# A change to a kernel

A Trainium2 kernel in raw Bass. Each change is traced through the code before it is run; then its result is given, and at the end why.

## The inputs

From the reference program:

~~~python
kernel_name = 'mk_seq_preln_d2_jaxref_r8_1d0784'
~~~

The reference program's inputs, by name, type and shape:

~~~text
L0_attn_x: float32 [2, 1024, 128]
L0_attn_Wq: float32 [128, 128]
L0_attn_Wk: float32 [128, 128]
L0_attn_Wv: float32 [128, 128]
L0_attn_Wo: float32 [128, 128]
L0_attn_W_gamma: float32 [16]
L0_attn_b_gamma: float32 [16]
L0_attn_W_lambda: float32 [16]
L0_attn_b_lambda: float32 [16]
L0_ffn_router_w: float32 [16, 128]
L0_ffn_bias: float32 [16]
L0_ffn_gate_w: float32 [16, 128, 128]
L0_ffn_up_w: float32 [16, 128, 128]
L0_ffn_down_w: float32 [16, 128, 128]
L0_ffn_sh_gate_w: float32 [128, 256]
L0_ffn_sh_up_w: float32 [128, 256]
L0_ffn_sh_down_w: float32 [256, 128]
L1_attn_A: float32 [128, 128]
L1_attn_B: float32 [128, 128]
L1_attn_C: float32 [128, 128]
L1_attn_gamma: float32 [128]
L1_attn_beta: float32 [128]
L1_ffn_q_w: float32 [128, 128]
L1_ffn_q_b: float32 [128]
L1_ffn_k_w: float32 [128, 64]
L1_ffn_k_b: float32 [64]
L1_ffn_v_w: float32 [128, 64]
L1_ffn_v_b: float32 [64]
L1_ffn_o_w: float32 [128, 128]
L1_ffn_o_b: float32 [128]
L1_ffn_router_w: float32 [128, 8]
L1_ffn_router_b: float32 [8]
L1_ffn_w1: float32 [8, 128, 256]
L1_ffn_b1: float32 [8, 256]
L1_ffn_w2: float32 [8, 256, 128]
L1_ffn_b2: float32 [8, 128]
~~~

## The kernel

This version passes the check below. Parts that the changes do not touch are left out, as marked.

~~~python
from contextlib import ExitStack
import concourse.bass as bass
from concourse import mybir
F32 = mybir.dt.float32
I32 = mybir.dt.int32
F16 = mybir.dt.float16
BF16 = mybir.dt.bfloat16
ALU = mybir.AluOpType
ACT = mybir.ActivationFunctionType
AX = mybir.AxisListType.X
B, T, D = 2, 1024, 128
P = 128
NT = B * T // P
TB = T // P
CH = 512
# ... lines 16 to 22 stand in the diff
HG = 4
NHG = H3 // HG
LN_EPS = 1e-5
ZSCALE = 64.0
RSQRT_SEED = float(0x5F3759DF)
class Chain:
    def __init__(self, eng, sem, base=0):
        self.eng, self.sem, self.base, self.n = eng, sem, base, 0
    def __call__(self, ins):
        self.n += 1
        ins.then_inc(self.sem, 1)
        self.eng.wait_ge(self.sem, self.base + self.n)
        return ins
# ... lines 36 to 40 left out
        link(nc.vector.scalar_tensor_tensor(out=t, in0=x, scalar=-0.5, in1=t, op0=ALU.mult, op1=ALU.mult))
        link(nc.vector.scalar_tensor_tensor(out=y, in0=t, scalar=1.5, in1=y, op0=ALU.add, op1=ALU.mult))
def ln_moments(nc, link, stats, small):
    mean, rstd, dif, cv = (small[:, k, :] for k in range(4))
    nc.vector.tensor_tensor(dif, stats[:, :, 1], stats[:, :, 4], ALU.subtract)
    nc.vector.tensor_tensor(mean, stats[:, :, 1], stats[:, :, 4], ALU.add)
    link(nc.vector.tensor_tensor(cv, stats[:, :, 2], stats[:, :, 5], ALU.add))
    nc.vector.tensor_scalar(mean, mean, 0.5, None, ALU.mult)
    nc.vector.tensor_scalar(cv, cv, 1.0 / D, LN_EPS, ALU.mult, ALU.add)
    link(nc.vector.tensor_tensor(dif, dif, dif, ALU.mult))
    link(nc.vector.scalar_tensor_tensor(out=cv, in0=dif, scalar=0.25, in1=cv, op0=ALU.mult, op1=ALU.add))
    rsqrt(nc, link, rstd, cv, dif)
def layer_norm(nc, link, dst, src, stats, small, done, n=NT):
    for i in range(n):
        ins = nc.vector.bn_stats(stats[:, i, :], src[:, i, :])
    link(ins)
    ln_moments(nc, link, stats, small)
# ... lines 58 to 63 stand in the diff
        def sb(name, shape, dt=F32):
            return ctx.enter_context(nc.sbuf_tensor(name, shape, dt))
        def sem(name):
            return ctx.enter_context(nc.semaphore(name))
        banks = ctx.enter_context(nc.psum_tensor("banks", [P, 8, 512], F32))
        ps = [banks[:, i, :] for i in range(8)]
        m = {
            "x": sb("x", [P, NT, D]), "xn": sb("xn", [P, NT, D]), "xT": sb("xT", [P, B * T]),
            "stats": sb("stats", [P, NT, 6]), "small": sb("small", [P, 4, NT]),
            "ident": sb("ident", [P, P]), "banks": banks,
        }
# ... lines 75 to 86 stand in the diff
        stored = sem("stored")
        with nc.Block() as block:
            @block.sync
            def _(sp):
                o = out.rearrange("b (i p) d -> p (b i) d", p=P)
                for c in range(NC):
                    sp.dma_start(o[:, 4 * c:4 * c + 4, :], m["x"][:, 4 * c:4 * c + 4, :]).then_inc(stored, 16)
                sp.wait_ge(stored, 16 * NC)
def scoped(nc, own):
    def sb(name, shape, dt=F32):
        return own.enter_context(nc.sbuf_tensor(name, shape, dt))
    def sem(name):
        return own.enter_context(nc.semaphore(name))
    return sb, sem
def gated_recurrence(nc, own, a, m, g, ps):
    sb, sem = scoped(nc, own)
    x, xn, xT, stats, small, ident = (m[k] for k in ("x", "xn", "xT", "stats", "small", "ident"))
# ... lines 104 to 106 left out
    par = sb("par", [P, 4, H1])
# ... lines 108 to 117 left out
    S = sb("S", [P, 2, T])
    qS = sb("qS", [P, 2, T])
    ld_w, ld_p, ld_o = sem("a_ld_w"), sem("a_ld_p"), sem("a_ld_o")
    dve, xn_done, xT_ps, xT_done = sem("a_dve"), sem("a_xn"), sem("a_xT_ps"), sem("a_xT")
    rep, proj, proj_out, kt_ps, ksq_done, s_done = (sem("a_" + n) for n in
                                                     ("rep", "proj", "proj_out", "kt", "ksq", "s"))
    z_done, th_done, gate_done, exp_ps, rho_out, u_done = (sem("a_" + n) for n in
                                                          ("z", "th", "gate", "exp", "rho", "u"))
    rho_spread, g_spread = sem("a_rho_spread"), sem("a_g_spread")
    k_ps, w_done, S_done, qS_done, o_ps = (sem("a_" + n) for n in ("kps", "w", "S", "qS", "o"))
    def spread(gate):
        return gate.rearrange("p i (h o) -> p (i h) o", o=1).broadcast_to([P, NT * H1, DK])
    with nc.Block() as block:
        @block.sync
        def _(sp):
            xin = a["x"].rearrange("b (i p) d -> p (b i) d", p=P)
            for c in range(NC):
                sp.dma_start(x[:, 4 * c:4 * c + 4, :], xin[:, 4 * c:4 * c + 4, :]).then_inc(g["ld_x"][c], 16)
# ... lines 136 to 182 left out
        def _(pe):
# ... lines 184 to 200 left out
            for c in range(NC):
# ... lines 202 to 207 left out
                for k in range(2):
                    for i in range(4):
                        mm = nc.tensor.transpose(ps[2 * (c % 2) + k][:, P * i:P * i + P],
# ... lines 211 to 217 left out
            def key_column(n):
                if n >= 2:
                    pe.wait_ge(w_done, n - 1)
                for h in range(2):
                    c = T * (n // DK) + CH * h
                    mm = nc.tensor.matmul(ps[2 * (n % 2) + h][:], wk_rep[:, n % DK, :], xT[:, c:c + CH],
# ... lines 224 to 226 left out
            for n in range(B * DK):
# ... lines 228 to 231 left out
                for i in range(TB):
                    mm = nc.tensor.matmul(ps[4 + 2 * b + i // 4][:, P * (i % 4):P * (i % 4) + P],
# ... lines 234 to 237 left out
        def _(ve):
# ... lines 239 to 258 left out
            for k in range(2):
                link(nc.vector.tensor_tensor(gat[:, k], s1[:], bc(2 * k), ALU.mult))
                ins = nc.vector.tensor_tensor(gat[:, k], gat[:, k], bc(2 * k + 1), ALU.add)
                if k == 0:
                    link(ins)
            ins.then_inc(z_done, 1)
            ve.wait_ge(th_done, 1)
# ... lines 266 to 272 left out
            for c in range(NC):
                ve.wait_ge(exp_ps, 2 * c + 2)
                cols = slice(CH * c, CH * c + CH)
                nc.vector.tensor_tensor(uT[:, cols], vT[:, cols], ps[2 * (c % 2) + 1][:], ALU.mult).then_inc(u_done, 1)
            ve.wait_ge(u_done, NC)
            ve.wait_ge(rho_out, NC)
            for n in range(B * DK):
                b = n // DK
                ve.wait_ge(k_ps, n + 1)
                for h in range(2):
                    ins = nc.vector.tensor_tensor(w[:, n % 2, CH * h:CH * h + CH],
                                                  uT[:, T * b + CH * h:T * b + CH * h + CH],
                                                  ps[2 * (n % 2) + h][:], ALU.mult)
                ins.then_inc(w_done, 1)
# ... lines 287 to 289 left out
                nc.vector.tensor_tensor_scan(S[:, n % 2, :], rhoE[:, T * b:T * b + T], w[:, n % 2, :], 0.0,
                                             ALU.mult, ALU.add).then_inc(S_done, 1)
            for b in range(B):
                ve.wait_ge(o_ps, DK * (b + 1))
                for h in range(2):
                    i = TB * b + 4 * h
                    xs = x[:, i:i + 4, :].rearrange("p i d -> p (i d)")
                    nc.vector.tensor_tensor(xs, xs, ps[4 + 2 * b + h][:], ALU.add)
def turn_tiles(nc, eng, ps, src, ident, ready, turned, first=0):
    for i in range(first, first + NT):
        eng.wait_ge(ready, i + 1)
        nc.tensor.transpose(ps[i // 4][:, P * (i % 4):P * (i % 4) + P], src[:, i, :], ident[:]).then_inc(turned, 1)
# ... lines 302 to 308 stand in the diff
    low_g = sb("b_low_g", [P, NG, NG])
    sc = sb("b_sc", [P, NT, E0])
    s = sb("b_s", [P, NT, E0])
    gs = sb("b_gs", [P, 6, NT, NG])
# ... lines 313 to 327 stand in the diff
            sp.dma_start(rw[:], a["router0"]).then_inc(ld_c, 16)
            sp.dma_start(bias[:], a["bias0"].rearrange("(o e) -> o e", o=1).broadcast_to([P, E0])).then_inc(ld_c, 16)
            sp.dma_start(low_e[:].rearrange("p i j -> p (i j)"),
# ... lines 331 to 344 stand in the diff
                act.wait_ge(xT_ps, 4 * c + 4)
                nc.scalar.copy(xT[:, CH * c:CH * c + CH], ps[c][:]).then_inc(xT_done, 1)
            act.wait_ge(logit, 1)
# ... lines 348 to 358 stand in the diff
            pe.wait_ge(ld_c, 64)
            pe.wait_ge(xT_done, NC)
            for i in range(NT):
# ... lines 362 to 393 stand in the diff
            nc.vector.memset(tot[:], 0.0).then_inc(hu_done, 2)
            nc.vector.memset(rk[:], 0.0).then_inc(acc_done, 2)
            layer_norm(nc, link, xn, x, stats, small, xn_done)
            ve.wait_ge(esig, 1)
            flat = lambda t: t.rearrange("p i e -> p (i e)")
            link(nc.vector.tensor_scalar(flat(sc[:]), flat(sc[:]), 1.0, None, ALU.add))
            link(nc.vector.reciprocal(flat(sc[:]), flat(sc[:])))
            link(nc.vector.tensor_tensor(s[:], sc[:], bias[:].rearrange("p (o e) -> p o e", o=1).broadcast_to([P, NT, E0]),
# ... lines 402 to 415 left out
            link(nc.vector.tensor_tensor(s_g, s_g, keep_e, ALU.mult))
            link(nc.vector.tensor_scalar(flat(keep), flat(keep), 1.0, None, ALU.subtract))
            link(nc.vector.tensor_tensor(s_g, s_g, keep_e, ALU.add))
            ranks(nc, link, rk[:], s[:], rank, low_e, E0)
            link(nc.vector.tensor_scalar(flat(rk[:]), flat(rk[:]), float(K0), None, ALU.is_lt))
            link(nc.vector.tensor_tensor(sc[:], sc[:], rk[:], ALU.mult))
            link(nc.vector.tensor_reduce(tot[:], sc[:], AX, ALU.add))
# ... lines 423 to 454 stand in the diff
    other = val.rearrange("p t (o j) -> p t o j", o=1).broadcast_to([P, NT, n, n])
    own = val.rearrange("p t (i o) -> p t i o", o=1).broadcast_to([P, NT, n, n])
    lower = low[:].rearrange("p (o i) j -> p o (i j)", o=1).broadcast_to([P, NT, n * n])
    nc.vector.tensor_tensor(gt, other, own, ALU.is_gt)
    link(nc.vector.tensor_tensor(eq, other, own, ALU.is_equal))
    link(nc.vector.tensor_tensor(scratch[:, 1, :, 0:n * n], scratch[:, 1, :, 0:n * n], lower, ALU.mult))
    link(nc.vector.tensor_tensor(gt, gt, eq, ALU.add))
    link(nc.vector.tensor_reduce(out, gt, AX, ALU.add))
# ... lines 463 to 470 stand in the diff
    gb = sb("c_gb", [P, 2, D])
    h1 = sb("c_h1", [P, RING, B], F16)
# ... lines 473 to 557 stand in the diff
            link(ins)
            ln_moments(nc, link, stats, small)
            for i in range(NT):
                ins = nc.vector.tensor_scalar(xn[:, i, :], ps[i // 4][:, P * (i % 4):P * (i % 4) + P],
                                              small[:, 0, i:i + 1], small[:, 1, i:i + 1], ALU.subtract, ALU.mult)
            link(ins)
            whole = lambda k: gb[:, k, :].rearrange("p (o e) -> p o e", o=1).broadcast_to([P, NT, D])
# ... lines 565 to 567 left out
def attention_experts(nc, own, a, m, g, ps):
    sb, sem = scoped(nc, own)
# ... lines 570 to 576 left out
GROUPS = B * NHG
UNITS = HG * TB
AHEAD = 4
PIECES = 4
PIECE = T // PIECES
TURN_AT = 6
MAX_AT = UNITS - 2
READ = 2 * PIECES
# ... lines 585 to 593 left out
def attention(nc, own, a, m, g, ps, mla):
    sb, sem = scoped(nc, own)
    x, xn, xT, stats, small, ident = (m[k] for k in ("x", "xn", "xT", "stats", "small", "ident"))
# ... lines 597 to 621 left out
    ld_c, dve, xn_done, xT_ps, xT_done = (sem("d_" + n) for n in ("ldc", "dve", "xn", "xT_ps", "xT"))
    qk_ps, qk_done, split, v_ps, v_done, hs_in = (sem("d_" + n) for n in ("qk_ps", "qk", "split", "v_ps", "v", "hs"))
    r_ps, r_out, km_done, qh_done, vs_done = (sem("d_" + n) for n in ("r_ps", "r_out", "km", "qh", "vs"))
    s_ps, s_max, m_done, qm_ps, qm_out = (sem("d_" + n) for n in ("s_ps", "smax", "m", "qm_ps", "qm_out"))
    e_ps, e_done, pv, ot_done, ot_ps, ao_done = (sem("d_" + n) for n in ("e_ps", "e", "pv", "ot", "ot_ps", "ao"))
# ... lines 627 to 640 left out
    with nc.Block() as block:
# ... lines 642 to 701 left out
        def _(pool):
# ... lines 703 to 705 left out
            nc.gpsimd.tensor_tensor(x[:], x[:], xn[:], ALU.add).then_inc(hs_in, 1)
            def one_head_rows(dst, side, n, done):
                for hh in range(HG):
                    src = rows[:, side, bass.ds(n, 1), :].rearrange("p o t -> p (o t)")
                    nc.gpsimd.tensor_tensor(dst[:, hh, :], src, col[:, 3 + hh:4 + hh].broadcast_to([P, T]), ALU.mult).then_inc(done, 1)
# ... lines 711 to 713 left out
            pool.wait_ge(ld_c, LOADS)
# ... lines 715 to 718 left out
            pool.wait_ge(v_done, B)
            pool.wait_ge(vs_done, 1)
            values_of(0, 0)
            def group(n, k, more):
                if more:
                    pool.wait_ge(s_ps, n * (2 * UNITS) + 2 * UNITS)
                    one_head_rows(qh[:, k], 0, n + 2, qh_done)
                pool.wait_ge(e_ps, n * UNITS + 1)
                one_head_rows(km[:, 1 - k], 1, n + 1, km_done)
                pool.wait_ge(pv, n * (TB * PIECES) + (READ + 1))
# ... lines 729 to 735 left out
        def _(pe):
            turn_tiles(nc, pe, ps, xn, ident, xn_done, xT_ps)
            pe.wait_ge(ld_c, LOADS)
            for c in range(NC):
                pe.wait_ge(xT_done, c + 1)
                nc.tensor.matmul(ps[4 + c][:], wqk[:], xT[:, CH * c:CH * c + CH], start=True, stop=True).then_inc(qk_ps, 1)
# ... lines 742 to 745 left out
            def spread(i):
                n, side, h = SPREADS[i]
                c = (n // NHG) * T + CH * h
                if i >= 6:
                    pe.wait_ge(r_out, i - 5)
                for k in range(PARTS):
                    if i < 4:
                        pe.wait_ge(split, PARTS * (c // CH) + k + 1)
# ... lines 754 to 774 stand in the diff
                for h in range(2):
                    nc.tensor.matmul(ps[h][:], idb[:], rows[:, 0, bass.ds(n, 1), CH * h:CH * h + CH].rearrange("p o t -> p (o t)"),
                                     start=True, stop=False, skip_group_check=True)
                    for i in range(4):
                        st = 4 * h + i
                        mm = nc.tensor.matmul(ps[h][:, P * i:P * i + P], mrow[:, st].rearrange("p h c -> p (h c)"), idb[:],
                                              start=False, stop=True, skip_group_check=True)
                    mm.then_inc(qm_ps, 1)
            def weights(n, k, u):
                tt, hh = u // HG, u % HG
                if not isinstance(n, int) or n or u >= 2:
                    pe.wait_ge(e_done, n * UNITS + (u - 1))
                for h in range(2):
                    mm = nc.tensor.matmul(ps[2 + 2 * (u % 2) + h][:], km[:, k, hh, P * tt:P * tt + P],
                                          qm[:, k, CH * h:CH * h + CH], start=True, stop=True)
                mm.then_inc(e_ps, 1)
            def values(n, k, v):
                tt, piece = v // PIECES, v % PIECES
                if piece == 0:
                    pe.wait_ge(e_done, n * UNITS + HG * (tt + 1))
                c = PIECE * piece
                for hh in range(HG):
                    mm = nc.tensor.matmul(ps[6 + c // CH][32 * hh:32 * hh + 32, c % CH:c % CH + PIECE], vs[:, k, tt, hh, :],
# ... lines 798 to 800 left out
                mm.then_inc(pv, 1)
            def turn_outputs(n, seen):
                pe.wait_ge(ot_done, n * 2 + 2)
                pe.wait_ge(s_max, seen)
                for i in range(TB):
                    mm = nc.tensor.transpose(ps[i // 4][:, P * (i % 4):P * (i % 4) + P], ot[:, P * i:P * i + P], ident[:])
                mm.then_inc(ot_ps, 1)
            def group(n, k, before, after):
                seen = lambda u: n * (2 * UNITS) + (2 * UNITS + 2 * (u + AHEAD))
                for u in range(UNITS):
# ... lines 811 to 817 stand in the diff
                        pe.wait_ge(vs_done, n + 2)
                    if u >= PIECES:
# ... lines 820 to 832 stand in the diff
                spread(i)
            pe.wait_ge(qh_done, HG)
            pe.wait_ge(v_done, B)
            done = 4
            for u in range(UNITS):
                scores(0, 0, u)
                while done < len(SPREADS) and done < 4 + (u + 1):
# ... lines 840 to 850 left out
            pe.wait_ge(ao_done, GROUPS - 1)
            turn_outputs(GROUPS - 1, GROUPS * 2 * UNITS)
            pe.wait_ge(ao_done, GROUPS)
            for i in range(NT):
                nc.tensor.transpose(ps[i // 4][0:LAT, P * (i % 4):P * (i % 4) + P], ao[:, i, :], ident[:]).then_inc(aoT_ps, 1)
            for c in range(NC):
                pe.wait_ge(aoT_done, c + 1)
                nc.tensor.matmul(ps[4 + c][:], wo[:], aoT[:, CH * c:CH * c + CH], start=True, stop=True).then_inc(mla_ps, 1)
        @block.vector
        def _(ve):
# ... lines 861 to 863 left out
            for c in range(NC):
# ... lines 865 to 871 left out
                if c == 0:
                    ve.wait_ge(ld_c, LOADS)
                    for b in range(B):
                        ve.wait_ge(v_ps, NT)
                        nc.vector.tensor_tensor(vall[:, NHG * b:NHG * b + NHG].rearrange("p g s h k -> p s g (h k)"),
                                                ps[b][:].rearrange("p (s g e) -> p s g e", s=TB, g=NHG),
                                                vb[:].rearrange("p (o g e) -> p o g e", o=1, g=NHG).broadcast_to([P, TB, NHG, HG * KPH]),
                                                ALU.add).then_inc(v_done, 1)
# ... lines 880 to 931 left out
    sb, sem = scoped(nc, own)
    x, ident = m["x"], m["ident"]
    wt = sb("e_wt", [P, 2, 4, D])
# ... lines 935 to 943 left out
    tot = sb("e_tot", [P, NT])
    combT = sb("e_combT", [E1, B * T])
    act_ = sb("e_act", [P, 2, 2, CH])
    ld_c, ld_w = sem("e_ld_c"), [sem("e_ld_w0"), sem("e_ld_w1")]
    b_cur = sem("e_b_cur")
    dve, logit, arg, ex_done, comb_done = (sem("e_" + n) for n in ("dve", "logit", "arg", "ex", "comb"))
    cT_ps, cT_done, b_ps, h_ps, act_done, y_ps, acc_done = (sem("e_" + n) for n in
                                                           ("cT_ps", "cT", "b_ps", "h", "act", "y", "acc"))
# ... lines 952 to 1006 left out
            def up(k, e, c):
                if k or c >= 2:
                    pe.wait_ge(act_done, e * (2 * NC) + 2 * (c - 1))
                for h in range(2):
                    nc.tensor.matmul(ps[2 * (c % 2) + h][:], wt[:, k, h, :], mla[:, CH * c:CH * c + CH],
                                     start=True, stop=True).then_inc(h_ps, 1)
            def down(k, e, c):
                pe.wait_ge(act_done, e * (2 * NC) + (2 * c + 2))
                pe.wait_ge(acc_done, e * NC + (c + 1))
                for i in range(4):
                    for h in range(2):
                        mm = nc.tensor.matmul(ps[4 + c % 2][:, P * i:P * i + P], act_[:, c % 2, h, P * i:P * i + P],
                                              wt[:, k, 2 + h, :], start=(h == 0), stop=(h == 1))
                mm.then_inc(y_ps, 1)
# ... lines 1021 to 1110 left out
~~~

## The check

Each version is built for the chip and then run in the instruction-level simulator with its race detector on. The run must end, and the outputs must be finite and agree with the reference within bounds. A version can fail by a data race, a semaphore race, a deadlock, NaN or inf, wrong values, a read of memory that it has not written, or a refusal by the build. The simulator fills memory that was never written with NaN and refuses most reads of bytes that still belong to an earlier tile.

## Change 1, to the kernel above

~~~diff
--- before.py
+++ after.py
@@ -16,7 +16,9 @@
 NC = B * T // CH
 H1, DK = 16, 8
 E0, NG, TKG, K0, NSH = 16, 4, 2, 4, 2
-W0 = E0 + NSH
+WR = 4
+SEG = 256
+SEGS = T // SEG
 H3, KPH = 16, 4
 LAT = H3 * KPH
 E1, TOPK = 8, 2
@@ -58,6 +60,9 @@
     for i in range(n):
         nc.vector.tensor_scalar(dst[:, i, :], src[:, i, :], small[:, 0, i:i + 1], small[:, 1, i:i + 1],
                                 ALU.subtract, ALU.mult).then_inc(done, 1)
+def seg_tiles(c):
+    n = SEG // P
+    return [b * TB + c * n + q for b in range(B) for q in range(n)]
 def build(nc, a, out, stage):
     ctx = ExitStack()
     with ctx:
@@ -75,12 +80,15 @@
         g = {"ld_x": [sem(f"ld_x{i}") for i in range(NC)], "ld_id": sem("ld_id")}
         with ExitStack() as own:
             gated_recurrence(nc, own, a, m, g, ps)
-        if stage >= 2:
-            with ExitStack() as own:
-                grouped_experts(nc, own, a, m, g, ps)
-        if stage >= 3:
-            with ExitStack() as own:
-                gelu_recurrence(nc, own, a, m, g, ps)
+        with ExitStack() as both:
+            m["wt"] = both.enter_context(nc.sbuf_tensor("wt", [P, WR, 3, D], F32))
+            m["comb"] = both.enter_context(nc.sbuf_tensor("comb", [P, NT, E0], F32))
+            if stage >= 2:
+                with ExitStack() as own:
+                    grouped_experts(nc, own, a, m, g, ps)
+            if stage >= 3:
+                with ExitStack() as own:
+                    gelu_recurrence(nc, own, a, m, g, ps)
         if stage >= 4:
             with ExitStack() as own:
                 attention_experts(nc, own, a, m, g, ps)
@@ -302,7 +310,8 @@
 def grouped_experts(nc, own, a, m, g, ps):
     sb, sem = scoped(nc, own)
     x, xn, xT, stats, small, ident = (m[k] for k in ("x", "xn", "xT", "stats", "small", "ident"))
-    wt = sb("b_wt", [P, 2, 3, D])
+    wt, comb = m["wt"], m["comb"]
+    wsh = sb("b_wsh", [P, NSH, 3, D])
     rw = sb("b_rw", [P, E0])
     bias = sb("b_bias", [P, E0])
     low_e = sb("b_low_e", [P, E0, E0])
@@ -313,15 +322,15 @@
     rank = sb("b_rank", [P, 2, NT, E0 * E0])
     rk = sb("b_rk", [P, NT, E0])
     tot = sb("b_tot", [P, NT])
-    comb = sb("b_comb", [P, NT, W0])
     th = sb("b_th", [P, 2, CH])
-    act_ = sb("b_act", [P, 4, CH])
-    ld_c, ld_w = sem("b_ld_c"), [sem("b_ld_w0"), sem("b_ld_w1")]
+    act_ = sb("b_act", [P, 2, CH])
+    ld_c, ld_s, ld_w = sem("b_ld_c"), sem("b_ld_s"), [sem(f"b_ld_w{j}") for j in range(WR)]
     dve, xn_done, xT_ps, xT_done = sem("b_dve"), sem("b_xn"), sem("b_xT_ps"), sem("b_xT")
     logit, esig = sem("b_logit"), sem("b_esig")
-    h_ps, u_ps, th_done, hu_done, h_free, y_ps, acc_done = (sem("b_" + n) for n in
-                                                          ("h", "u", "th", "hu", "hfree", "y", "acc"))
+    h_ps, u_ps, th_done, hu_done, y_ps, acc_done = (sem("b_" + n) for n in ("h", "u", "th", "hu", "y", "acc"))
     gtmp = sem("b_gtmp")
+    SHARED = NSH * NC
+    first = xT[:].rearrange("p (b t) -> p b t", b=B)[:, :, 0:SEG]
     with nc.Block() as block:
         @block.sync
         def _(sp):
@@ -331,14 +340,16 @@
                          a["low_e"].rearrange("(o e) -> o e", o=1).broadcast_to([P, E0 * E0])).then_inc(ld_c, 16)
             sp.dma_start(low_g[:].rearrange("p i j -> p (i j)"),
                          a["low_g"].rearrange("(o e) -> o e", o=1).broadcast_to([P, NG * NG])).then_inc(ld_c, 16)
-            w = a["moe0"].rearrange("(f k) r c -> k f r c", k=2)
-            for k in range(2):
-                sp.dma_start(wt[:, k].rearrange("p m c -> p (m c)"), w[k, 0]).then_inc(ld_w[k], 16)
-            with nc.sync.Fori(1, W0 // 2) as f:
-                for k in range(2):
-                    sp.wait_ge(y_ps, f * (2 * NC) + (k - 1) * NC)
-                    sp.dma_start(wt[:, k].rearrange("p m c -> p (m c)"),
-                                 w[k, bass.ds(f, 1)].rearrange("o r c -> r (o c)")).then_inc(ld_w[k], 16)
+            for k in range(NSH):
+                sp.dma_start(wsh[:, k].rearrange("p m c -> p (m c)"), a["moe0"][E0 + k]).then_inc(ld_s, 16)
+            w = a["moe0"][0:E0].rearrange("(f k) r c -> k f r c", k=WR)
+            for j in range(WR):
+                sp.dma_start(wt[:, j].rearrange("p m c -> p (m c)"), w[j, 0]).then_inc(ld_w[j], 16)
+            with nc.sync.Fori(1, E0 // WR) as f:
+                for j in range(WR):
+                    sp.wait_ge(y_ps, f * WR + (SHARED - WR + j + 1))
+                    sp.dma_start(wt[:, j].rearrange("p m c -> p (m c)"),
+                                 w[j, bass.ds(f, 1)].rearrange("o r c -> r (o c)")).then_inc(ld_w[j], 16)
         @block.scalar
         def _(act):
             for c in range(NC):
@@ -348,11 +359,13 @@
             nc.scalar.activation(sc[:].rearrange("p i e -> p (i e)"), ps[4][:, 0:NT * E0], ACT.Exp,
                                  scale=-1.0).then_inc(esig, 1)
             nc.scalar.preload_act_table(ACT.Tanh)
-            with nc.scalar.Fori(0, W0) as e:
-                for c in range(NC):
-                    act.wait_ge(h_ps, e * NC + (c + 1))
-                    act.wait_ge(hu_done, e * NC + (c + 1))
-                    nc.scalar.activation(th[:, c % 2, :], ps[c % 2][:], ACT.Tanh, scale=0.5).then_inc(th_done, 1)
+            def half_tanh(n, k):
+                act.wait_ge(h_ps, n + 1)
+                act.wait_ge(hu_done, n + 1)
+                nc.scalar.activation(th[:, k, :], ps[k][:], ACT.Tanh, scale=0.5).then_inc(th_done, 1)
+            with nc.scalar.Fori(0, (SHARED + E0) // 2) as f:
+                for k in range(2):
+                    half_tanh(f * 2 + k, k)
         @block.tensor
         def _(pe):
             turn_tiles(nc, pe, ps, xn, ident, xn_done, xT_ps)
@@ -362,32 +375,38 @@
                 mm = nc.tensor.matmul(ps[4][:, E0 * i:E0 * i + E0], xT[:, P * i:P * i + P], rw[:], start=True, stop=True)
             mm.then_inc(logit, 1)
             pe.wait_ge(esig, 1)
-            def up(k, e, c):
-                pe.wait_ge(hu_done, e * NC + (c + 1))
-                nc.tensor.matmul(ps[c % 2][:], wt[:, k, 0, :], xT[:, CH * c:CH * c + CH], start=True,
-                                 stop=True).then_inc(h_ps, 1)
-                nc.tensor.matmul(ps[2 + c % 2][:], wt[:, k, 1, :], xT[:, CH * c:CH * c + CH], start=True,
-                                 stop=True).then_inc(u_ps, 1)
-            def down(k, e, c):
-                pe.wait_ge(hu_done, e * NC + (c + 3))
-                pe.wait_ge(acc_done, e * NC + (c + 1))
+            def up(n, k, w, cols):
+                pe.wait_ge(hu_done, n + 1)
+                nc.tensor.matmul(ps[k][:], w[:, 0, :], cols, start=True, stop=True).then_inc(h_ps, 1)
+                nc.tensor.matmul(ps[2 + k][:], w[:, 1, :], cols, start=True, stop=True).then_inc(u_ps, 1)
+            def down(n, k, w):
+                pe.wait_ge(hu_done, n + 3)
+                pe.wait_ge(acc_done, n + 1)
                 for i in range(4):
-                    mm = nc.tensor.matmul(ps[4 + c % 2][:, P * i:P * i + P], act_[:, c, P * i:P * i + P],
-                                          wt[:, k, 2, :], start=True, stop=True)
+                    mm = nc.tensor.matmul(ps[4 + k][:, P * i:P * i + P], act_[:, k, P * i:P * i + P],
+                                          w[:, 2, :], start=True, stop=True)
                 mm.then_inc(y_ps, 1)
-                return mm
-            with nc.tensor.Fori(0, W0 // 2) as f:
-                for k in range(2):
-                    e = f * 2 + k
-                    pe.wait_ge(ld_w[k], f * 16 + 16)
-                    up(k, e, 0)
-                    up(k, e, 1)
-                    down(k, e, 0)
-                    up(k, e, 2)
-                    down(k, e, 1)
-                    up(k, e, 3)
-                    down(k, e, 2)
-                    down(k, e, 3)
+            pe.wait_ge(ld_s, 16 * NSH)
+            for n in range(SHARED):
+                c = n % NC
+                up(n, n % 2, wsh[:, n // NC], xT[:, CH * c:CH * c + CH])
+                if n:
+                    down(n - 1, 1 - n % 2, wsh[:, (n - 1) // NC])
+            pe.wait_ge(ld_w[0], 16)
+            up(SHARED, 0, wt[:, 0], first)
+            down(SHARED - 1, 1, wsh[:, NSH - 1])
+            with nc.tensor.Fori(0, E0 // WR - 1) as f:
+                for j in range(WR):
+                    nxt = (j + 1) % WR
+                    pe.wait_ge(ld_w[nxt], f * 16 + (16 if j + 1 < WR else 32))
+                    up(f * WR + (SHARED + j + 1), (j + 1) % 2, wt[:, nxt], first)
+                    down(f * WR + (SHARED + j), j % 2, wt[:, j])
+            for j in range(WR):
+                n = SHARED + E0 - WR + j
+                if j + 1 < WR:
+                    pe.wait_ge(ld_w[j + 1], 16 * (E0 // WR))
+                    up(n + 1, (j + 1) % 2, wt[:, j + 1], first)
+                down(n, j % 2, wt[:, j])
         @block.vector
         def _(ve):
             link = Chain(ve, dve)
@@ -423,32 +442,39 @@
             link(nc.vector.tensor_scalar(tot[:], tot[:], 1e-20, None, ALU.add))
             link(nc.vector.reciprocal(tot[:], tot[:]))
             link(nc.vector.tensor_scalar(tot[:], tot[:], 1.25, None, ALU.mult))
-            nc.vector.tensor_tensor(comb[:, :, 0:E0], sc[:],
-                                    tot[:].rearrange("p (i o) -> p i o", o=1).broadcast_to([P, NT, E0]), ALU.mult)
-            link(nc.vector.memset(comb[:, :, E0:W0], 0.5))
-            def silu(e, c):
-                ve.wait_ge(th_done, e * NC + (c + 1))
-                nc.vector.scalar_tensor_tensor(out=act_[:, c, :], in0=th[:, c % 2, :], scalar=1.0, in1=ps[c % 2][:],
+            link(nc.vector.tensor_tensor(comb[:], sc[:], tot[:].rearrange("p (i o) -> p i o", o=1).broadcast_to([P, NT, E0]),
+                                         ALU.mult))
+            def silu(n, k):
+                ve.wait_ge(th_done, n + 1)
+                nc.vector.scalar_tensor_tensor(out=act_[:, k, :], in0=th[:, k, :], scalar=1.0, in1=ps[k][:],
                                                op0=ALU.add, op1=ALU.mult).then_inc(gtmp, 1)
-                ve.wait_ge(u_ps, e * NC + (c + 1))
-                ve.wait_ge(gtmp, e * NC + (c + 1))
-                nc.vector.tensor_tensor(act_[:, c, :], act_[:, c, :], ps[2 + c % 2][:], ALU.mult).then_inc(hu_done, 1)
-            def accumulate(e, c):
-                ve.wait_ge(y_ps, e * NC + (c + 1))
-                for i in range(4 * c, 4 * c + 4):
-                    ins = nc.vector.scalar_tensor_tensor(out=x[:, i, :], in0=ps[4 + c % 2][:, P * (i % 4):P * (i % 4) + P],
-                                                         scalar=comb[:, i, bass.ds(e, 1)], in1=x[:, i, :],
-                                                         op0=ALU.mult, op1=ALU.add)
+                ve.wait_ge(u_ps, n + 1)
+                ve.wait_ge(gtmp, n + 1)
+                nc.vector.tensor_tensor(act_[:, k, :], act_[:, k, :], ps[2 + k][:], ALU.mult).then_inc(hu_done, 1)
+            def accumulate(n, k, tiles, weight):
+                ve.wait_ge(y_ps, n + 1)
+                ve.wait_ge(acc_done, n + 2)
+                for q, i in enumerate(tiles):
+                    ins = nc.vector.scalar_tensor_tensor(out=x[:, i, :], in0=ps[4 + k][:, P * q:P * q + P],
+                                                         scalar=weight(i), in1=x[:, i, :], op0=ALU.mult, op1=ALU.add)
                 ins.then_inc(acc_done, 1)
-            with nc.vector.Fori(0, W0) as e:
-                silu(e, 0)
-                silu(e, 1)
-                accumulate(e, 0)
-                silu(e, 2)
-                accumulate(e, 1)
-                silu(e, 3)
-                accumulate(e, 2)
-                accumulate(e, 3)
+            def shared(n):
+                accumulate(n, n % 2, range(4 * (n % NC), 4 * (n % NC) + 4), lambda i: 0.5)
+            def expert(n, k, e):
+                accumulate(n, k, seg_tiles(0), lambda i: comb[:, i, bass.ds(e, 1)])
+            silu(0, 0)
+            for n in range(1, SHARED):
+                silu(n, n % 2)
+                shared(n - 1)
+            silu(SHARED, 0)
+            shared(SHARED - 1)
+            with nc.vector.Fori(0, E0 // 2 - 1) as f:
+                for k in range(2):
+                    silu(f * 2 + (SHARED + 1 + k), 1 - k)
+                    expert(f * 2 + (SHARED + k), k, f * 2 + k)
+            silu(SHARED + E0 - 1, 1)
+            expert(SHARED + E0 - 2, 0, E0 - 2)
+            expert(SHARED + E0 - 1, 1, E0 - 1)
 def ranks(nc, link, out, val, scratch, low, n):
     gt = scratch[:, 0, :, 0:n * n].rearrange("p t (i j) -> p t i j", j=n)
     eq = scratch[:, 1, :, 0:n * n].rearrange("p t (i j) -> p t i j", j=n)
@@ -463,8 +489,12 @@
 def gelu_recurrence(nc, own, a, m, g, ps):
     sb, sem = scoped(nc, own)
     x, xn, xT, stats, small, ident = (m[k] for k in ("x", "xn", "xT", "stats", "small", "ident"))
+    wt, comb = m["wt"], m["comb"]
     HALF = 32
     RING = 2 * HALF
+    SLOT = RING // WR
+    ROUNDS = SEG // RING
+    GATE, TANH, UP, GATED, HIDDEN, DOWN, ADD = 0, 2, 4, 4, 8, 10, 12
     wABC = sb("c_w", [P, 3, D])
     A12 = sb("c_A12", [P, 2, D], F16)
     A1f = sb("c_A1f", [P, D])
@@ -473,85 +503,200 @@
     h2 = sb("c_h2", [P, RING, B], F16)
     hf = sb("c_hf", [P, RING, B])
     hall = sb("c_hall", [P, B, T])
-    ld_w, dve, xn_done, xT_ps, xT_done = (sem("c_" + n) for n in ("ldw", "dve", "xn", "xT_ps", "xT"))
+    xc = sb("c_xc", [P, 4, D])
+    cc = sb("c_cc", [P, 4, E0])
+    nx = sb("c_nx", [P, 4, D])
+    nxT = sb("c_nxT", [P, B, SEG])
+    stats4 = sb("c_stats4", [P, 4, 6])
+    small4 = sb("c_small4", [P, 4, 4])
+    th = sb("c_th", [P, 4, P])
+    hid = sb("c_hid", [P, 4, P])
+    ld_a, ld_w = sem("c_lda"), [sem(f"c_ld_w{j}") for j in range(WR)]
+    dve, nx_done, nxT_ps, nxT_done, xc_in = (sem("c_" + n) for n in ("dve", "nx", "nxT_ps", "nxT", "xc"))
     zero, split, h1_done, hf_done, h2_done, z_ps, kept = (sem("c_" + n) for n in
                                                          ("zero", "split", "h1", "hf", "h2", "z", "kept"))
-    y_ps, nrm, out_done = sem("c_y"), sem("c_nrm"), sem("c_out")
-    xs = xT[:].rearrange("p (b t) -> p t b", b=B)
+    gate_ps, up_ps, down_ps, th_done, gated, hid_done, added = (sem("c_" + n) for n in
+                                                               ("gate", "up", "down", "th", "gated", "hid", "added"))
+    y_ps, nrm = sem("c_y"), sem("c_nrm")
+    xv = x[:].rearrange("p (b c q) d -> p c b q d", b=B, q=SEG // P)
+    cv = comb[:].rearrange("p (b c q) e -> p c b q e", b=B, q=SEG // P)
+    pairs = lambda t: t[:].rearrange("p (b q) d -> p b q d", b=B)
+    def chunks(engine, body):
+        with engine.Fori(0, SEGS - 1) as c:
+            body(c, True)
+        body(SEGS - 1, False)
     with nc.Block() as block:
         @block.sync
         def _(sp):
             for k, name in enumerate(("AT", "BT", "CT")):
-                sp.dma_start(wABC[:, k, :], a[name]).then_inc(ld_w, 16)
+                sp.dma_start(wABC[:, k, :], a[name]).then_inc(ld_a, 16)
             for k, name in enumerate(("gamma", "beta")):
-                sp.dma_start(gb[:, k, :], a[name].rearrange("(o e) -> o e", o=1).broadcast_to([P, D])).then_inc(ld_w, 16)
+                sp.dma_start(gb[:, k, :], a[name].rearrange("(o e) -> o e", o=1).broadcast_to([P, D])).then_inc(ld_a, 16)
+            w = a["moe0"][0:E0].rearrange("(f k) r c -> k f r c", k=WR)
+            with nc.sync.Fori(0, SEGS - 1) as c:
+                with nc.sync.Fori(0, E0 // WR) as f:
+                    for j in range(WR):
+                        sp.wait_ge(down_ps, c * (4 * E0) + f * (4 * WR) + 4 * (j + 1))
+                        sp.dma_start(wt[:, j].rearrange("p m c -> p (m c)"),
+                                     w[j, bass.ds(f, 1)].rearrange("o r c -> r (o c)")).then_inc(ld_w[j], 16)
         @block.scalar
         def _(act):
-            for c in range(NC):
-                act.wait_ge(xT_ps, 4 * c + 4)
-                nc.scalar.copy(xT[:, CH * c:CH * c + CH], ps[c][:]).then_inc(xT_done, 1)
             nc.scalar.preload_act_table(ACT.Gelu)
-            with nc.scalar.Fori(0, T // RING) as r:
-                for s in range(RING):
-                    if s % HALF == 0:
-                        act.wait_ge(kept, r * 2 + (s // HALF + 1))
-                    z = ps[4 + 2 * (s // HALF) + s % 2][:, B * (s % HALF // 2):B * (s % HALF // 2) + B]
-                    act.wait_ge(z_ps, r * RING + (s + 1))
-                    nc.scalar.activation(h1[:, s, :], z, ACT.Gelu, scale=1.0 / ZSCALE).then_inc(h1_done, 1)
-                    nc.scalar.activation(hf[:, s, :], z, ACT.Gelu, scale=1.0 / ZSCALE).then_inc(hf_done, 1)
+            def chunk(c, beside):
+                act.wait_ge(nxT_ps, c + 1)
+                nc.scalar.copy(nxT[:].rearrange("p b t -> p (b t)"), ps[0][:]).then_inc(nxT_done, 1)
+                with nc.scalar.Fori(0, ROUNDS) as r:
+                    steps = c * SEG + r * RING
+                    tiles = c * (4 * E0) + r * (4 * WR)
+                    for s in range(RING):
+                        if s % HALF == 0:
+                            act.wait_ge(kept, c * (2 * ROUNDS) + r * 2 + (s // HALF + 1))
+                        z = ps[4 + 2 * (s // HALF) + s % 2][:, B * (s % HALF // 2):B * (s % HALF // 2) + B]
+                        act.wait_ge(z_ps, steps + (s + 1))
+                        nc.scalar.activation(h1[:, s, :], z, ACT.Gelu, scale=1.0 / ZSCALE).then_inc(h1_done, 1)
+                        nc.scalar.activation(hf[:, s, :], z, ACT.Gelu, scale=1.0 / ZSCALE).then_inc(hf_done, 1)
+                        i = s % SLOT - TANH
+                        if beside and 0 <= i < 4:
+                            act.wait_ge(gate_ps, tiles + (4 * (s // SLOT) + 2 * (i // 2) + 2))
+                            nc.scalar.activation(th[:, i, :], ps[i // 2][:, P * (i % 2):P * (i % 2) + P], ACT.Tanh,
+                                                 scale=0.5).then_inc(th_done, 1)
+            chunks(nc.scalar, chunk)
         @block.gpsimd
         def _(pool):
             nc.gpsimd.memset(hall[:, 0, 0:2], 0.0).then_inc(kept, 2)
-            with nc.gpsimd.Fori(0, T // RING) as r:
-                for k in range(2):
-                    pool.wait_ge(hf_done, r * RING + HALF * (k + 1))
-                    nc.gpsimd.tensor_copy(hall[:, :, bass.ds(r * RING + k * HALF, HALF)],
-                                          hf[:, HALF * k:HALF * k + HALF, :].rearrange("p t b -> p b t")).then_inc(kept, 1)
+            def chunk(c, beside):
+                if beside:
+                    pool.wait_ge(nx_done, c * 4 + 4)
+                    nc.gpsimd.tensor_copy(pairs(xc), xv[:, c + 1]).then_inc(xc_in, 1)
+                    nc.gpsimd.tensor_copy(pairs(cc), cv[:, c + 1]).then_inc(xc_in, 1)
+                with nc.gpsimd.Fori(0, ROUNDS) as r:
+                    for k in range(2):
+                        pool.wait_ge(hf_done, c * SEG + r * RING + HALF * (k + 1))
+                        nc.gpsimd.tensor_copy(hall[:, :, bass.ds(c * SEG + r * RING + k * HALF, HALF)],
+                                              hf[:, HALF * k:HALF * k + HALF, :].rearrange("p t b -> p b t")).then_inc(kept, 1)
+                if beside:
+                    pool.wait_ge(added, c * (4 * E0) + (4 * E0 + 4))
+                    nc.gpsimd.tensor_copy(xv[:, c + 1], pairs(xc)).then_inc(xc_in, 1)
+            for c in range(SEGS):
+                chunk(c, c < SEGS - 1)
         @block.tensor
         def _(pe):
-            turn_tiles(nc, pe, ps, xn, ident, xn_done, xT_ps)
-            pe.wait_ge(xT_done, NC)
             pe.wait_ge(zero, 2)
             pe.wait_ge(split, 1)
             def inputs(k, par, t0):
-                nc.tensor.matmul(ps[4 + 2 * k + par][:, 0:HALF], wABC[:, 1, :], xs[:, bass.ds(t0, HALF // 2, step=2), :],
+                nc.tensor.matmul(ps[4 + 2 * k + par][:, 0:HALF], wABC[:, 1, :],
+                                 nxT[:].rearrange("p b t -> p t b")[:, bass.ds(t0, HALF // 2, step=2), :],
                                  start=True, stop=True, skip_group_check=True)
-            with nc.tensor.Fori(0, T // RING) as r:
-                inputs(0, 0, r * RING)
-                inputs(0, 1, r * RING + 1)
-                for s in range(RING):
-                    prev = (s - 1) % RING
-                    z = ps[4 + 2 * (s // HALF) + s % 2][:, B * (s % HALF // 2):B * (s % HALF // 2) + B]
-                    pe.wait_ge(h1_done, r * RING + (s + 1))
-                    nc.tensor.matmul(z, A12[:, 1, :], h1[:, prev, :], start=False, stop=True, skip_group_check=True)
-                    nc.tensor.matmul(z, A12[:, 0, :], h1[:, prev, :], start=False, stop=True, skip_group_check=True)
-                    pe.wait_ge(h2_done, r * RING + (s + 1))
-                    nc.tensor.matmul(z, A12[:, 0, :], h2[:, prev, :], start=False, stop=True,
-                                     skip_group_check=True).then_inc(z_ps, 1)
-                    if s in (4, 5):
-                        inputs(1, s % 2, r * RING + (HALF + s % 2))
+            def beside_step(s, c, r, tiles):
+                j, w = s // SLOT, s % SLOT
+                before = tiles + 4 * j
+                if GATE <= w < GATE + 4 or UP <= w < UP + 4:
+                    up = w >= UP
+                    i = w % 4
+                    if w == GATE:
+                        pe.wait_ge(ld_w[j], c * (16 * (E0 // WR)) + r * 16 + 16)
+                        pe.wait_ge(added, before + 4)
+                    t = c * SEG + ((i // 2) * T + SEG + P * (i % 2))
+                    nc.tensor.matmul(ps[2 * up + i // 2][:, P * (i % 2):P * (i % 2) + P], wt[:, j, int(up), :],
+                                     xT[:, bass.ds(t, P)], start=True, stop=True).then_inc(up_ps if up else gate_ps, 1)
+                elif DOWN <= w < DOWN + 4:
+                    i = w - DOWN
+                    pe.wait_ge(hid_done, before + (2 * (i // 2) + 2))
+                    nc.tensor.matmul(ps[i // 2][:, P * (i % 2):P * (i % 2) + P], hid[:, i, :], wt[:, j, 2, :],
+                                     start=True, stop=True).then_inc(down_ps, 1)
+            def chunk(c, beside):
+                for i in range(4):
+                    pe.wait_ge(nx_done, c * 4 + (i + 1))
+                    mm = nc.tensor.transpose(ps[0][:, P * i:P * i + P], nx[:, i, :], ident[:])
+                mm.then_inc(nxT_ps, 1)
+                with nc.tensor.Fori(0, ROUNDS) as r:
+                    steps = c * SEG + r * RING
+                    tiles = c * (4 * E0) + r * (4 * WR)
+                    pe.wait_ge(nxT_done, c + 1)
+                    inputs(0, 0, r * RING)
+                    inputs(0, 1, r * RING + 1)
+                    for s in range(RING):
+                        prev = (s - 1) % RING
+                        z = ps[4 + 2 * (s // HALF) + s % 2][:, B * (s % HALF // 2):B * (s % HALF // 2) + B]
+                        pe.wait_ge(h1_done, steps + (s + 1))
+                        nc.tensor.matmul(z, A12[:, 1, :], h1[:, prev, :], start=False, stop=True, skip_group_check=True)
+                        nc.tensor.matmul(z, A12[:, 0, :], h1[:, prev, :], start=False, stop=True, skip_group_check=True)
+                        pe.wait_ge(h2_done, steps + (s + 1))
+                        nc.tensor.matmul(z, A12[:, 0, :], h2[:, prev, :], start=False, stop=True,
+                                         skip_group_check=True).then_inc(z_ps, 1)
+                        if beside:
+                            beside_step(s, c, r, tiles)
+                        if s in (SLOT - 2, SLOT - 1):
+                            inputs(1, s % 2, r * RING + (HALF + s % 2))
+            chunks(nc.tensor, chunk)
+            pe.wait_ge(kept, T // HALF + 2)
             for i in range(NT):
-                if i == 0:
-                    pe.wait_ge(kept, T // HALF + 2)
                 hp = hall[:].rearrange("p b t -> p (b t)")[:, P * i:P * i + P]
                 nc.tensor.matmul(ps[i // 4][:, P * (i % 4):P * (i % 4) + P], hp, wABC[:, 2, :],
                                  start=True, stop=True).then_inc(y_ps, 1)
         @block.vector
         def _(ve):
-            link = Chain(ve, dve)
+            NORM = 15
             nc.vector.memset(h1[:, RING - 1, :], 0.0).then_inc(h1_done, 1)
             nc.vector.memset(h2[:, RING - 1, :], 0.0).then_inc(h2_done, 1)
             nc.vector.memset(hf[:, RING - 1, :], 0.0).then_inc(zero, 2)
-            layer_norm(nc, link, xn, x, stats, small, xn_done)
-            ve.wait_ge(ld_w, 80)
+            nc.vector.memset(th[:], 0.0).then_inc(down_ps, 4)
+            nc.vector.memset(hid[:], 0.0).then_inc(added, 4)
+            def norm(n, link, tiles):
+                for i in range(4):
+                    ins = nc.vector.bn_stats(stats4[:, i, :], tiles[i])
+                link(ins)
+                ln_moments(nc, link, stats4, small4)
+                for i in range(4):
+                    nc.vector.tensor_scalar(nx[:, i, :], tiles[i], small4[:, 0, i:i + 1], small4[:, 1, i:i + 1],
+                                            ALU.subtract, ALU.mult).then_inc(nx_done, 1)
+                assert link.n == NORM
+            norm(0, Chain(ve, dve), [x[:, i, :] for i in seg_tiles(0)])
+            link = Chain(ve, dve, NORM)
+            ve.wait_ge(ld_a, 80)
             link(nc.vector.tensor_scalar(wABC[:, 0:2], wABC[:, 0:2], ZSCALE, None, ALU.mult))
             link(nc.vector.tensor_copy(A12[:, 0, :], wABC[:, 0, :]))
             link(nc.vector.tensor_copy(A1f[:], A12[:, 0, :]))
             nc.vector.tensor_tensor(A12[:, 1, :], wABC[:, 0, :], A1f[:], ALU.subtract).then_inc(split, 1)
-            with nc.vector.Fori(0, T // RING) as r:
-                for s in range(RING):
-                    ve.wait_ge(hf_done, r * RING + (s + 1))
-                    nc.vector.tensor_tensor(h2[:, s, :], hf[:, s, :], h1[:, s, :], ALU.subtract).then_inc(h2_done, 1)
+            LINKS = NORM + link.n
+            def beside_step(s, c, r, tiles):
+                j, w = s // SLOT, s % SLOT
+                before = tiles + 4 * j
+                if GATED <= w < GATED + 4:
+                    i = w - GATED
+                    ve.wait_ge(th_done, before + (2 * (i // 2) + 2))
+                    nc.vector.scalar_tensor_tensor(out=hid[:, i, :], in0=th[:, i, :], scalar=1.0,
+                                                   in1=ps[i // 2][:, P * (i % 2):P * (i % 2) + P],
+                                                   op0=ALU.add, op1=ALU.mult).then_inc(gated, 1)
+                elif HIDDEN <= w < HIDDEN + 4:
+                    i = w - HIDDEN
+                    ve.wait_ge(up_ps, before + (2 * (i // 2) + 2))
+                    ve.wait_ge(gated, before + (i + 1))
+                    nc.vector.tensor_tensor(hid[:, i, :], hid[:, i, :], ps[2 + i // 2][:, P * (i % 2):P * (i % 2) + P],
+                                            ALU.mult).then_inc(hid_done, 1)
+                elif ADD <= w < ADD + 4:
+                    i = w - ADD
+                    if s == ADD:
+                        ve.wait_ge(xc_in, c * 3 + 2)
+                    ve.wait_ge(down_ps, before + (2 * (i // 2) + 6))
+                    nc.vector.scalar_tensor_tensor(out=xc[:, i, :], in0=ps[i // 2][:, P * (i % 2):P * (i % 2) + P],
+                                                   scalar=cc[:, i, bass.ds(r * WR + j, 1)], in1=xc[:, i, :],
+                                                   op0=ALU.mult, op1=ALU.add).then_inc(added, 1)
+            def chunk(c, beside):
+                with nc.vector.Fori(0, ROUNDS) as r:
+                    steps = c * SEG + r * RING
+                    tiles = c * (4 * E0) + r * (4 * WR)
+                    for s in range(RING):
+                        ve.wait_ge(hf_done, steps + (s + 1))
+                        nc.vector.tensor_tensor(h2[:, s, :], hf[:, s, :], h1[:, s, :], ALU.subtract).then_inc(h2_done, 1)
+                        if beside:
+                            beside_step(s, c, r, tiles)
+                if beside:
+                    ve.wait_ge(added, c * (4 * E0) + (4 * E0 + 4))
+                    norm(c + 1, Chain(ve, dve, c * NORM + LINKS), [xc[:, i, :] for i in range(4)])
+            chunks(nc.vector, chunk)
+            link = Chain(ve, dve, LINKS + (SEGS - 1) * NORM)
+            ve.wait_ge(xc_in, 3 * (SEGS - 1))
             for i in range(NT):
                 ve.wait_ge(y_ps, i + 1 if i % 4 else i + 4)
                 ins = nc.vector.bn_stats(stats[:, i, :], ps[i // 4][:, P * (i % 4):P * (i % 4) + P])
@@ -754,21 +899,21 @@
                     mm = nc.tensor.matmul(bank_of(i)[:], sel[:, n % NHG, side, k, :], part[:, k, c:c + CH],
                                           start=(k == 0), stop=(k == PARTS - 1))
                 mm.then_inc(r_ps, 1)
-            def scores(n, k, u):
-                for h in range(2):
+            def scores(n, k, u, halves=(0, 1)):
+                for h in halves:
                     if not isinstance(n, int) or n or u:
                         pe.wait_ge(s_max, n * (2 * UNITS) + (2 * u + h - 1))
                     nc.tensor.matmul(ps[h][:], qh[:, k, u % HG, P * (u // HG):P * (u // HG) + P],
                                      rows[:, 1, bass.ds(n, 1), CH * h:CH * h + CH].rearrange("p o t -> p (o t)"),
                                      start=True, stop=True).then_inc(s_ps, 1)
-            def scores_after(n, k, u, after):
+            def scores_after(n, k, u, after, h):
                 if u + AHEAD < UNITS:
                     if after >= 1:
-                        scores(n + 1, 1 - k, u + AHEAD)
+                        scores(n + 1, 1 - k, u + AHEAD, (h,))
                 elif after >= 2:
-                    if u + AHEAD == UNITS:
+                    if u + AHEAD == UNITS and h == 0:
                         pe.wait_ge(qh_done, n * HG + 3 * HG)
-                    scores(n + 2, k, u + AHEAD - UNITS)
+                    scores(n + 2, k, u + AHEAD - UNITS, (h,))
             def q_and_max(n, seen):
                 pe.wait_ge(m_done, n + 1)
                 pe.wait_ge(s_max, seen)
@@ -811,7 +956,20 @@
                     if u == 0:
                         pe.wait_ge(qm_out, n * 2 + 2)
                         pe.wait_ge(km_done, n * HG + HG)
+                    if before and u == TURN_AT:
+                        turn_outputs(n - 1, seen(u) if after else GROUPS * 2 * UNITS)
+                    if not (before and u == TURN_AT) and not (after and u == MAX_AT + 1):
+                        scores_after(n, k, u, after, 0)
                     weights(n, k, u)
+                    if before and u == TURN_AT:
+                        pe.wait_ge(ao_done, n)
+                        scores_after(n, k, u, after, 0)
+                    if after and u == MAX_AT + 1:
+                        pe.wait_ge(qm_out, n * 2 + 4)
+                        scores_after(n, k, u, after, 0)
+                        scores_after(n, k, u, after, 1)
+                    else:
+                        scores_after(n, k, u, after, 1)
                     if before and u < PIECES:
                         values(n - 1, 1 - k, UNITS - PIECES + u)
                     if u == PIECES:
@@ -820,13 +978,6 @@
                         if before and u in (PIECES, PIECES + 2):
                             pe.wait_ge(ot_done, n * 2 - 1 + (u - PIECES) // 2)
                         values(n, k, u - PIECES)
-                    if before and u == TURN_AT:
-                        turn_outputs(n - 1, seen(u) if after else GROUPS * 2 * UNITS)
-                    if before and u == TURN_AT and after:
-                        pe.wait_ge(ao_done, n)
-                    if u == MAX_AT + 1 and after:
-                        pe.wait_ge(qm_out, n * 2 + 4)
-                    scores_after(n, k, u, after)
                     if u == MAX_AT and after:
                         q_and_max(n + 1, seen(u + 1) if after == 2 else GROUPS * 2 * UNITS)
             for i in range(4):
~~~

### Trace

1. Hunks.
- Constants: WR=4, SEG=256, SEGS=4; `seg_tiles(0)` = [0,1,8,9].
- `build`: `wt` [P,4,3,D] and `comb` [P,16,16] outlive stages 2 and 3.
- `grouped_experts`: `wsh`, two-slot `act_`, `ld_s`, `ld_w[0..3]`; units 0..7 shared over all tokens, 8..23 routed over `first`; banks 0..5.
- `gelu_recurrence`: four chunks, ROUNDS=4, SLOT=16; routed experts of segment c+1 run in banks 0..3 beside the recurrence (banks 4..7); new tiles `xc, cc, nx, nxT, th, hid`; semaphores `gate_ps, up_ps, down_ps, th_done, gated, hid_done, added, xc_in`.
- `attention`: `scores` split by half; `turn_outputs` moved before `weights`.

2. Stage 2 counts. `hu_done` and `acc_done` start at 2. `up(n)` waits `hu_done>=n+1` (silu(n-2) done), freeing banks k and 2+k. `down(n)` waits `hu_done>=n+3` (silu(n)) and `acc_done>=n+1` (accumulate(n-2)). Is `act_[:,k]` overwritten by silu(n+2) while down(n) reads it? accumulate(n), with its `y_ps>=n+1`, stands before silu(n+2) on VectorE, which closes it. Weight reload at f=1, j=0 waits `y_ps>=4+5=9`, down(8), the user of slot 0. Last loop trip f=2, j=3: up(20) waits `ld_w[0]>=64`, four loads. Tail reaches down(23); ScalarE runs 12×2=24 units; VectorE ends at expert(23,1,15). All counts agree.

3. Stage 3 weights. `ld_w` is new and starts at 0. Sync, c=0, f=0, j=0: waits `down_ps>=4`, met by the preset `memset(th[:]).then_inc(down_ps, 4)`. j=1 waits 8 = preset plus the four downs of expert 0. So the first fill of slot 1 arrives only after expert 0's downs; PE waits `ld_w[1]>=16` at s=16, after those downs at s=10..13, so no cycle. In general the load for expert E waits 4+4E, the downs of all earlier experts, so slot E%4 is free. Last: c=2, f=3, j=3 waits 128+48+16=192=4+4·47. PE waits 128+48+16=192 on `ld_w[3]`, twelve loads. No prefetch, but consistent.

4. PE `beside_step`. w 0..3 gate (tile i into bank i//2), w 4..7 up (bank 2+i//2), w 10..13 down. Column `t = c*256 + (i//2)*1024 + 256 + 128*(i%2)`; at c=2, i=3: 512+1024+256+128=1920, ending at 2048. `xT` still holds stage 2's normalised input, since stage 3 no longer writes it. Gate waits `added>=before+4` = preset plus all adds of earlier experts, so banks 0, 1 are free.

5. Bank 0/1 sharing within one expert (before=0).
- ScalarE tanh i=0,1 at w=2,3 wait `gate_ps>=2`; i=2,3 wait 4. Both gate tiles of that bank are written first.
- VectorE GATED i=0,1 (w=4,5) wait `th_done>=2`; i=2,3 wait 4. ScalarE has left that bank.
- HIDDEN i at w=8..11 waits `up_ps>=2` or 4 and `gated>=i+1`.
- Down i=0,1 wait `hid_done>=2`; HIDDEN 1 waited `gated>=2`, so reads of bank 0 are complete. Down 2,3 wait `hid_done>=4`, giving `gated>=4`.
- ADD i=0,1 wait `down_ps>=6` = preset 4 plus downs 0,1; i=2,3 wait 8.
- Next up matmuls into banks 2, 3 follow the gate's `added` wait; the adds follow `down_ps`, which follow `hid_done`. `th` and `hid` reuse closes through the same chain.

6. Deadlock against the recurrence? PE step s+1 needs `h2_done>=s+2`, VectorE's h2(s), issued before its `beside_step(s)`. Down at w=10 waits `hid_done>=2`, from VectorE w=9, which needs `hf_done` of step 9, `up_ps>=2` and `gated>=2`. Down at w=12 needs VectorE w=11. ADD w=12 needs down w=11, whose step needs h2(10). ADD w=14 needs down w=13. Gate at s=16 needs ADD w=15, which needs hf(15), already fed by z(15). GATED w=4 waits tanh w=3, which waits gates 0,1. Every wait points backwards.

7. The adds into `xc[:, i]`. Expert E+1's add reads what expert E's add wrote, with no `added` wait on VectorE; PE's `added>=before+4` precedes the downs whose `down_ps` the add waits on, so the pair is ordered through PE.

8. GpSimd. Chunk c waits `nx_done>=4c+4`, the end of norm(c), which read `xc`; then it overwrites `xc` and `cc` (`xc_in` 3c+1, 3c+2). At the end of chunk c it waits `added>=64c+68` and copies `xc` back (`xc_in` 3c+3). Question: is the write-back read of `xc` in chunk c ordered against the write `tensor_copy(pairs(xc), xv[:, c + 1])` of chunk c+1? Between them stands only the `nx_done` wait, and norm(c+1) waits on `added`, not on `xc_in`. It is a same-queue write-after-read on the same partitions; the Trainium skill, GPSIMD Engine Reference, gives each core its own 16 partitions in order, so on that engine the bytes are safe. ADD waits `xc_in>=3c+2`, from one engine in order. The final `xc_in>=9` covers the write-backs.

9. Chunk boundary, bank 0. The transposes of chunk c+1 wait `nx_done`, after norm, after `added>=64c+68`; the bank is free. ScalarE copies it after `nxT_ps>=c+1`; PE waits `nxT_done>=c+1` before inputs and gates. `nxT` overwrite: the transposes follow the last `inputs` of chunk c on PE, and the Trainium skill, PSUM — Partial Sum Buffer, has matmuls completing in program order. `nx` rewrite in norm(c+1) follows `added`, downstream of the transposes. Layout: tiles [0,1,8,9] give "p (b t)" with t=256.

10. `inputs(1, ...)` moves from s=4,5 to s=14,15, later than before; ScalarE's reads of banks 6, 7 at s=62, 63 of the previous round are covered by `h1_done`; the `hf` read by `h2_done`, which follows `hf_done`. `inputs(0,...)` at round start is covered likewise.

11. NORM=15? `norm` links: bn_stats 1, `ln_moments` 3, `rsqrt` the rest, so 11 are needed; the head of `rsqrt` is left out (two links printed per iteration). LINKS=18; chain bases 18, 33, 48, then 63=18+45. Consistent if the assert holds.

12. ScalarE alternates Gelu and Tanh after preloading Gelu only; whether `gelu_and_others` holds tanh, the Trainium skill does not say; the ScalarE: Activation LUTs page has a back-end pass placing loads. Nested `Fori` with products of c and r, and `Chain.base` as a register expression, depend on the builder's registers, which the printed lines do not decide.

13. Attention. At u=TURN_AT, `seen(6)`=64n+84 counts the score halves issued for u<6 (64n+64+2·10), so moving `turn_outputs` earlier within u waits on issued work only. `ot_done>=2(n-1)+2` was already awaited as n*2 at u=6 (`n*2-1+1`), and depends on values(n-1) issued at u<4. Scores resume after `ao_done>=n`. At u=31 both halves follow `qm_out>=2n+4`. The `qh_done` wait stays at h==0, u=28, before half 0. `s_ps` order is unchanged.

14. Weighing. No certain fault appears. The riskiest new access is ScalarE, VectorE and TensorE sharing banks 0 and 1, closed by `ve.wait_ge(th_done, before + (2 * (i // 2) + 2))` and `pe.wait_ge(hid_done, ...)`. Residual risks, in order: a build refusal over nested-loop registers or the NORM assert, then the detector objecting to GpSimd's write-after-read on `xc`. The forecast is a pass, with moderate confidence.

Verdict before the run: it passes the check (chance of passing: 52 in 100).

### Result

The version failed with a data race.

~~~text
RaceCondition: Single-core race (core 0)
WRITE(c_xc) without proper synchronization with prior op READ(c_xc) which is Pool instruction #41, but this WRITE is only synchronized with Pool instructions through #38.
Prior Instruction I-2228 :  PL TensorCopy wait:S[c_added]>=68 out=[dt.float32@x_set+256:[[2048, 128], [1024, 2], [1, 256]]] in=[dt.float32@c_xc_set:[[512, 128], [1, 512]]]  update:S[c_xc]++1
Current Instruction I-2230 :  PL TensorCopy wait:S[c_nx]>=8 out=[dt.float32@c_xc_set:[[512, 128], [1, 512]]] in=[dt.float32@x_set+512:[[2048, 128], [1024, 2], [1, 256]]]  update:S[c_xc]++1
~~~

## Trying a fix

The prior instruction is GpSimd's write-back at the end of chunk 0: it waits `added>=68` (64c+68), reads `c_xc` and writes `x` from offset 256. The current one is the first copy of chunk 1: it waits `nx>=8` (4c+4) and overwrites `c_xc` with `x` from offset 512. It is covered through Pool #38; the read is #41. `norm(1)` waits only for `added`, so `nx_done` can reach 8 while the write-back still reads. Step 8 named this pair but accepted queue order; the check wants a completion wait. The change's `nc.gpsimd.tensor_copy(pairs(xc), xv[:, c + 1])`, reusing one buffer, sets it off. The repair can await the write-back's increment: three per chunk give `xc_in>=3c`. Waiting on GpSimd covers exactly the overwriter; the final `xc_in` wait already covers the later read of `x`.

~~~diff
--- before.py
+++ after.py
@@ -568,4 +568,6 @@
                 if beside:
                     pool.wait_ge(nx_done, c * 4 + 4)
+                    if c:
+                        pool.wait_ge(xc_in, c * 3)
                     nc.gpsimd.tensor_copy(pairs(xc), xv[:, c + 1]).then_inc(xc_in, 1)
                     nc.gpsimd.tensor_copy(pairs(cc), cv[:, c + 1]).then_inc(xc_in, 1)
~~~

Chunks 1 and 2 now wait for `xc_in` 3 and 6, exactly the increments issued before them, so the write-back has finished reading `xc`. The write-back depends only on adds already awaited by the norm, so no cycle arises. The `cc` copy follows the same wait, and no count or space changes. What remains is a fault hidden behind this one: the last chunk, the final norm or the reordered attention, where several lines are left out. Chance of passing: 77 in 100.

The patched version passed the check.

The run confirms that the added wait removes the reported race and that the check finds no other fault behind it; the patched version was not run on a chip. The wait really orders the refill after the write-back, so it cures the fault.

## Why change 1 failed

The rule comes from the message: for the race detector, GpSimd's program order does not put a write after an earlier read; a wait or an explicit drain must. Before the change nothing had to protect these lines, because `xc` and both copies are new in it.

The Trainium skill, GPSIMD Engine Reference, is narrower: each core keeps its 16 partitions and starts the next instruction after finishing its share, and the hazard it names is reading what another core wrote. Both copies keep the same partitions, so likely only the checker objects (not run on a chip).

The trace in hindsight. Step 8 asked the right question and saw that "norm(c+1) waits on `added`, not on `xc_in`", then closed it: "so on that engine the bytes are safe". It assumed that an argument about the chip also satisfies the race detector, though no line of code orders the pair. The printed code showed the gap: after the write-back of chunk 0, the first wait that covers its increment is VectorE's ADD wait `xc_in>=5` at c=1, which comes after the refill, and GpSimd had no wait on `xc_in`. Step 14 listed the pair last, yet it is unordered on every schedule.

Two slips: in step 8, norm(0) reads `x`, not `xc`. In step 13, the `ot_done` wait at u=6 now comes after `turn_outputs`, so it was not "already awaited"; `turn_outputs` makes that wait itself. The nested-loop and NORM risks of step 14 did not occur; the patched version has the same lines and passed.

To carry over. Where a GpSimd staging tile is copied out at the end of one trip and refilled by GpSimd on the next, find what orders the refill after the copy-out's completion: for example a wait on its increment, on GpSimd or on an engine whose own increment the refill then awaits, or an explicit drain on GpSimd. A wait on another engine that merely shares the copy-out's precondition, or queue order, does not satisfy the race detector.
